# A change to a kernel

A Trainium2 kernel in raw Bass. Each change is traced through the code before it is run; then its result is given, and at the end why.

## The inputs

From the reference program:

~~~python
kernel_name = 'mk_gnn_preln_d2_gnn_r64_f3a61f'
~~~

The reference program's inputs, by name, type and shape:

~~~text
x: float32 [100000, 64]
src: int32 [50000]
dst: int32 [50000]
edge_attr_64: float32 [50000, 64]
edge_type_32: int32 [50000]
L0_gnn_W1: float32 [64, 128]
L0_gnn_b1: float32 [128]
L0_gnn_W2: float32 [128, 64]
L0_gnn_b2: float32 [64]
L1_gnn_relation_weight: float32 [32, 64, 64]
L1_gnn_res_w1: float32 [64, 64]
L1_gnn_res_w2: float32 [64, 64]
~~~

## The kernel

This version passes the check below. Parts that the changes do not touch are left out, as marked.

~~~python
from contextlib import ExitStack
import concourse.bass as bass
from concourse import mybir
ALU = mybir.AluOpType
ACT = mybir.ActivationFunctionType
AX = mybir.AxisListType
F32 = mybir.dt.float32
F16 = mybir.dt.float16
I32 = mybir.dt.int32
P = 128
N = 100000
E = 50000
D = 64
HID = 128
R = 32
EPS = 1e-5
CB = 32
BROWS = P * CB
NB = -(-N // BROWS)
NPAD = NB * BROWS
KN = NB * CB
BW = CB * D
TAIL_P = (N - (NB - 1) * BROWS) // CB
TAIL_SPLIT = TAIL_P // 16 * 16
KE = 392
EFULL = E // KE
ETAIL = E - EFULL * KE
GT = 14
GE = KE // GT
EPAD = P * KE
ESPLIT = 112
MM = 512
KS = 424
# ... lines 34 to 36 left out
RW = 2 * D + 2
MW = D + 1
WW = RW + MW
CQ = MM // D
QROWS = P * CQ
# ... lines 42 to 50 left out
GW = GT * D
def after(eng, sem, value):
    if isinstance(value, int) and value <= 0:
        return
    eng.wait_ge(sem, value)
def known(value, at_least, below):
    return not isinstance(value, int) or at_least <= value < below
class Order:
    def __init__(self, eng, sem):
        self.eng, self.sem, self.n = eng, sem, 0
    def did(self, ins):
        ins.then_inc(self.sem, 1)
        self.n += 1
    def wait(self):
        self.eng.wait_ge(self.sem, self.n)
    def do(self, ins):
        self.did(ins)
        self.wait()
def build(nc, x, src, dst, eattr, etype, w1, b1, w2, b2, relw, rw1, rw2, out):
    with ExitStack() as ctx:
        def sb(name, shape, dt=F32):
            return ctx.enter_context(nc.sbuf_tensor(name, shape, dt))
        def sem(name):
            return ctx.enter_context(nc.semaphore(name))
        def sem2(name):
            return [sem(name + "_even"), sem(name + "_odd")]
        def sems(prefix, names):
            return {k: sem(f"{prefix}_{k}") for k in names.split()}
        g0_t = nc.dram_tensor("g0_by_node", (NPAD, D), F32).ap()
        g1_t = nc.dram_tensor("g1_by_node", (NQ * QROWS, D), F32).ap()
        x1_t = nc.dram_tensor("x1_by_node", (NPAD, D), F32).ap()
# ... lines 82 to 87 left out
        slot_t = nc.dram_tensor("slot_rows", (P * KS, RW), F32).ap()
        edge_t = nc.dram_tensor("edge_rows", (1 + EPAD, MW), F32).ap()
# ... lines 90 to 95 left out
        dsti = sb("dsti", [P, KE + 1], I32)
        dsafe = sb("dsafe", [P, KE], I32)
        meta = sb("meta", [P, KE, 2], I32)
        relf = sb("relf", [P, KE])
        key = sb("key", [P, KE + 1])
        same = sb("same", [P, KE + 1])
        head = sb("head", [P, KE])
        outi = sb("outi", [P, KE], I32)
# ... lines 104 to 109 stand in the diff
        tmp_j = sb("tmp_j", [P, KE], I32)
        lo_key = sb("lo_key", [P, KE])
        hi_key = sb("hi_key", [P, KE])
        pos = sb("pos", [P, KE])
        onesk = sb("onesk", [P, KE])
        cnt = sb("cnt", [P, 6, R])
        cnti = sb("cnti", [P, 2, R], I32)
        rel_no = sb("rel_no", [P, R])
        tile_no = sb("tile_no", [1, KS])
        tile_reli = sb("tile_reli", [1, KS], I32)
# ... lines 120 to 138 left out
        hsum = sb("hsum", [P, MW])
# ... lines 140 to 152 left out
        gbuf = sb("gbuf", [P, 2 * GT * MW])
        rbuf = sb("rbuf", [P, 2 * GT * MW])
        ebuf = sb("ebuf", [P, 9 * GW])
        chain = sb("chain", [P, 6 * MM])
# ... lines 157 to 163 stand in the diff
                n *= k
            words = buffer[:, at:at + (n + 1) // 2] if dt == F16 else buffer[:, at:at + n]
            words = words if dt == F32 else words.bitcast(dt)
            if len(shape) == 1:
                return words
            if len(shape) == 2:
                return words.rearrange("p (a b) -> p a b", b=shape[1])
            return words.rearrange("p (a b c) -> p a b c", b=shape[1], c=shape[2])
# ... lines 172 to 175 left out
        zero = part(arena, 10 * BW, [ZW])
        zero_slots = part(arena, 6 * BW, [ZW])
        iota_i = part(arena, 10 * BW + ZW, [KN], I32)
        eidi = part(arena, 10 * BW + ZW + KN, [KE], I32)
        rows_e = part(rbuf, 0, [2, GT, MW])
        rows_g = part(gbuf, 0, [2, GT, MW])
# ... lines 182 to 187 stand in the diff
        slot_ht = part(ebuf, 0, [2, GS, P])
        slot_z = part(ebuf, 2 * GS * P, [2, GS, D])
        slot_th = part(ebuf, 3 * GS * P, [2, GS, D])
        slot_q = part(ebuf, 4 * GS * P, [2, GS, D])
# ... lines 192 to 195 left out
        def slot(k):
            return arena[:, k * BW:(k + 1) * BW]
        def eslot(k, n=1):
            return ebuf[:, k * GW:(k + n) * GW]
        def cols(ap):
            return ap.rearrange("p (c f) -> p c f", f=D)
        def bank(k, n=1):
            return banks[:, k:k + n, :].rearrange("p a b -> p (a b)")
        def wide(ap, c, f=D):
            return ap.unsqueeze(2).to_broadcast([P, c, f])
        def b2_over(c):
            return b2_sb[:].unsqueeze(1).to_broadcast([P, c, D])
        filled, loaded, consts = sem("filled"), sem("inputs_loaded"), sem("pool_constants")
        prep, prep_pe, prep_act = sem("prep_steps"), sem("prep_products"), sem("prep_roots")
        zeroed, cleared = sem("zeros_stored"), sem("sums_cleared")
# ... lines 211 to 216 stand in the diff
        Q = sems("quad", "turned at h relu u g1 x1")
        q_g0, q_x, q_g1, q_x1 = (sem2("quad_" + k) for k in ("g0_loaded", "x_loaded", "g1_stored", "x1_stored"))
        B = sems("b", "rows centered square std h turned t o low leaky out")
        b_in, b_h, b_out = sem2("b_x1_loaded"), sem2("b_h_stored"), sem2("b_out_stored")
        e1 = sems("e1", "rows centered square std run head a turned at h relu u g1")
        e1_src = sem("e1_src_idx")
        e1_in, e1_got, e1_sent, e1_kept = (sem2("e1_" + k) for k in ("loaded", "rows_here", "rows_sent", "stored"))
        e2 = sems("e2", "run head rows centered square std h")
        e2_src = sem("e2_src_idx")
        e2_in, e2_got, e2_sent, e2_kept = (sem2("e2_" + k) for k in ("loaded", "rows_here", "rows_sent", "stored"))
        sort = sem("sort_steps")
        c = sems("perm", "tmp hf")
        c_meta = sem("perm_meta")
        c_ef, c_hd, c_sent = (sem2("perm_" + k) for k in ("features", "hd_loaded", "sent"))
        rel = sems("rel", "idx turned ht tr z th q att")
        rel_in, rel_got, rel_sent = ([sem(f"rel_{k}_{n}") for n in range(SB)] for k in ("loaded", "rows_here", "sent"))
        edges_in, soft, soft_pe, soft_exp = sem("edges_loaded"), sem("softmax_steps"), sem("softmax_rows"), sem("weights_ready")
        f = sems("f", "weighted run head rows two turned t o low leaky half out")
        f_in, f_sent = sem2("f_loaded"), sem2("f_sent")
        fix_in = sem("fix_loaded")
        fix = sems("fix", "ve act pe sent")
        for s, steps, first in ((A, 6, 0), (B, 5, 0), (e1, 8, 0), (e2, 9, 4)):
            s["steps"], s["first"] = steps, first
        at_step = {}
# ... lines 241 to 246 stand in the diff
        def row_steps(s, n, k):
            return s["steps"] * n + s["first"] + k
        def over_groups(eng, step):
            step(0, 0, 0)
            step(1, 1, 0)
# ... lines 252 to 265 stand in the diff
            with eng.Fori(1, NGS // SB) as i:
                for s in range(SB):
                    step(SB * i + s, s, s % 2, i)
            for j in range(NGS // SB * SB, NGS):
                step(j, j % SB, j % 2, j // SB)
        def over_perm(eng, step):
            whole = ETAIL // GT
            s0 = GE - 1 - whole
            assert s0 % 2 == 0
            step(0, 0, 0, "none")
            step(1, 1, 0, "none")
            with eng.Fori(1, s0 // 2) as i:
                step(2 * i, 0, i, "none")
                step(2 * i + 1, 1, i, "none")
# ... lines 280 to 289 left out
        def rows(table, b, parts=P, first=0):
            if isinstance(b, int):
                at = b * BROWS + first * CB
# ... lines 293 to 296 left out
        def move_block(eng, dram, here, b, signal, store):
            parts = [(0, P)]
            if isinstance(b, int) and b == NB - 1 and dram.shape[0] == N:
                parts = [(0, TAIL_SPLIT), (TAIL_SPLIT, TAIL_P)]
            for lo, hi in parts:
                there, mine = rows(dram, b, hi - lo, lo), here[lo:hi, :]
                eng.dma_start(there if store else mine, mine if store else there).then_inc(signal, 16)
        def all_landed(eng, signals, counts):
            for q in range(2):
                eng.wait_ge(signals[q], counts[q] if isinstance(counts, list) else counts)
        @block.sync
        def _(sp):
# ... lines 309 to 337 left out
            sp.dma_start(pads, zero[0:(EPAD - E) // 2, 0:2 * MW]).then_inc(zeroed, 16)
            rest = x1_t[NQ * QROWS:NPAD, :].rearrange("(p c) f -> p (c f)", p=P)
            sp.dma_start(rest, zero[:, 0:(NPAD - NQ * QROWS) // P * D]).then_inc(zeroed, 16)
            sp.wait_ge(zeroed, 16 * 2)
# ... lines 342 to 347 left out
            def keep_quad(n, q):
                sp.wait_ge(Q["x1"], 2 * (n + 1))
                sp.dma_start(quad_rows(g1_t, n), quad_buffer(2 + q)).then_inc(q_g1[q], 16)
                sp.dma_start(quad_rows(x1_t, n), quad_buffer(6 + q)).then_inc(q_x1[q], 16)
            def quad(n, q):
                if known(n, 2, NQ):
                    keep_quad(n - 2, q)
                if isinstance(n, int) and n == NQ - 1:
                    for lo, hi in ((0, Q_TAIL_P // 16 * 16), (Q_TAIL_P // 16 * 16, Q_TAIL_P)):
                        at = n * QROWS
# ... lines 358 to 361 left out
            def step_a(b, q, u):
# ... lines 363 to 369 left out
                        sp.sem_inc(waits_over["sp"], 1)
# ... lines 371 to 373 left out
                sp.wait_ge(A["g"], b + 1)
# ... lines 375 to 392 left out
            def step_e1(g, q, u):
# ... lines 394 to 402 left out
                sp.wait_ge(e1["a"], g + 1)
                sp.dma_start(group(a_t, g), eslot(5 + q)).then_inc(e1_kept[q], 16)
                if known(g, 0, G_QUADS):
                    quad(n + 1, 1)
                if isinstance(g, int) and g == G_QUADS:
# ... lines 408 to 411 left out
            over_both(sp, step_e1)
            all_landed(sp, q_x1, ALL_QUADS)
            all_landed(sp, e1_kept, 16 * (GE // 2))
# ... lines 415 to 448 stand in the diff
                sp.dma_start(eslot(2 + q), group(g1d_t, g)).then_inc(e2_in[q], 16)
# ... lines 450 to 464 stand in the diff
                step_e2(2 * i, 0, i)
                step_e2(2 * i + 1, 1, i)
# ... lines 467 to 473 stand in the diff
                g = GE - 1 - s
                after(sp, c["tmp"], s - 1)
                sp.sem_inc(waits_over["sp"], 1)
                sp.dma_start(eslot(q), group(hd_t, g)).then_inc(c_hd[q], 16)
                after(sp, c_sent[q], 16 * GT * u)
                for lo, hi in ((0, ESPLIT), (ESPLIT, EFULL)):
                    sp.dma_start(perm_rows[lo:hi, q, :, 0:D], by_edge[lo:hi, bass.ds(g * GT, GT), :]).then_inc(c_ef[q], 16)
                if kind == "whole":
                    sp.dma_start(perm_rows[EFULL:P, q, :, 0:D],
                                 eattr[bass.ds(g * GT + EFULL * KE, GT), :].unsqueeze(0)).then_inc(c_ef[q], 16)
# ... lines 484 to 488 left out
            def load_slots(j, s, q, u):
                after(sp, rel_sent[s], 16 * GS * u)
                by_lane = slot_t.rearrange("(l s) w -> l s w", l=P)
                sp.dma_start(slot_w[:, s, :, 0:RW], by_lane[:, bass.ds(j * GS, GS), :]).then_inc(rel_in[s], 16)
# ... lines 493 to 507 left out
        def _(dve):
            v = nc.vector
            tt, ts, stt = v.tensor_tensor, v.tensor_scalar, v.scalar_tensor_tensor
            def link(ins, signal, n):
                ins.then_inc(signal, 1)
                dve.wait_ge(signal, n)
# ... lines 514 to 542 left out
            def hot(t, k):
                after(dve, hot_used, t - 3)
                ts(lo_hot[:, k % 4, :], iota_h[:, 0:P], lo_key[:, bass.ds(t, 1)], None,
                   ALU.is_equal).then_inc(hot_made, 1)
                ts(hi_hot[:, k % 4, :], iota_h, hi_key[:, bass.ds(t, 1)], None,
                   ALU.is_equal).then_inc(hot_made, 1)
# ... lines 549 to 589 left out
            at_step["fix degrees"] = o.n
            dve.wait_ge(prep_act, 2)
            o.do(v.reciprocal(fix_s[:, 7:8], fix_s[:, 6:7]))
            def centre(s, n, st, c, xin, xc):
                link(v.tensor_reduce(st[:, 0, :], cols(xin), AX.X, ALU.add), s["rows"], row_steps(s, n, 1))
                link(ts(st[:, 1, :], st[:, 0, :], 1.0 / D, None, ALU.mult), s["rows"], row_steps(s, n, 2))
                tt(cols(xc), cols(xin), wide(st[:, 1, :], c), ALU.subtract).then_inc(s["centered"], 1)
            def deviation(s, n, st, sq):
                dve.wait_ge(s["square"], n + 1)
                link(v.tensor_reduce(st[:, 5, :], cols(sq), AX.X, ALU.add), s["rows"], row_steps(s, n, 3))
                ts(st[:, 2, :], st[:, 5, :], 1.0 / D, EPS, ALU.mult, ALU.add).then_inc(s["rows"], 1)
                dve.wait_ge(s["std"], n + 1)
# ... lines 602 to 607 stand in the diff
                after(dve, q_x1[q], 16 * u)
                link(tt(quad_buffer(6 + q), quad_buffer(2 + q), quad_buffer(4 + q), ALU.add), Q["x1"], 2 * n + 1)
                tt(cols(quad_buffer(6 + q)), cols(quad_buffer(6 + q)), b2_over(CQ), ALU.add).then_inc(Q["x1"], 1)
            def step_a(b, q, u):
                st = stat[:, q]
                dve.wait_ge(a_in[q], 16 * (u + 1) + (16 if isinstance(b, int) and b == NB - 1 else 0))
                centre(A, b, st, CB, slot(q), slot(2 + q))
                if known(b, 2, NB):
                    quad(2 * b - 4, 0, b - 2)
                deviation(A, b, st, slot(4 + q))
# ... lines 618 to 623 stand in the diff
                step_a(b, b % 2, b // 2)
            with dve.Fori(2, NB // 2) as i:
# ... lines 626 to 641 stand in the diff
                dve.wait_ge(cleared, n)
            clear(2)
            def step_e1(g, q, u):
                n = 2 * (NB - 1) + 2 * g
                dve.wait_ge(e1_in[q], 16 * (u + 1))
                centre(e1, g, estat[:], GT, eslot(q), eslot(2))
                if known(g, 0, G_QUADS + 1):
                    quad(n - 2, 0, NB - 2 + g)
                deviation(e1, g, estat[:], eslot(3))
# ... lines 651 to 657 stand in the diff
                link(tt(cols(eslot(5 + q)), rows_e[:, q, :, 0:D], wide(dinv_e[:, bass.ds(g * GT, GT)], GT), ALU.mult),
                     e1["rows"], row_steps(e1, g, 8))
                tt(eslot(5 + q), eslot(5 + q), eslot(4), ALU.add).then_inc(e1["a"], 1)
                if known(g, 0, G_QUADS + 1):
                    quad(n - 1, 1, NB - 2 + g)
# ... lines 663 to 670 stand in the diff
            o.do(v.tensor_copy(cnti[:, 0, :], totals))
            o.do(ts(cnti[:, 1, :], cnti[:, 0, :], P - 1, None, ALU.add))
            o.do(ts(cnti[:, 0, :], cnti[:, 1, :], 7, None, ALU.logical_shift_right))
            o.do(v.tensor_copy(cnt[:, 1, :], cnti[:, 0, :]))
            o.do(v.tensor_tensor_scan(out=cnt[:, 2, :], data0=onesk[:, 0:R], data1=cnt[:, 1, :],
                                      initial=0.0, op0=ALU.mult, op1=ALU.add))
            o.do(tt(cnt[:, 3, :], cnt[:, 2, :], cnt[:, 1, :], ALU.subtract))
            at_step["totals read"] = o.n + 1
            o.do(stt(out=cnt[:, 5, :], in0=cnt[:, 3, :], scalar=float(P), in1=before, op0=ALU.mult, op1=ALU.add))
            o.do(ts(cnt[:, 4, :], cnt[:, 5, :], -1.0, None, ALU.add))
            def place(r, done):
                dve.wait_ge(sort, done)
                link(ts(tmp_b[:, 0:KE], relf[:], rel_no[:, bass.ds(r, 1)], None, ALU.is_equal), sort, done + 1)
                link(v.tensor_tensor_scan(out=tmp_a[:, 0:KE], data0=onesk[:], data1=tmp_b[:, 0:KE],
                                          initial=cnt[:, 4, bass.ds(r, 1)], op0=ALU.mult, op1=ALU.add), sort, done + 2)
                link(tt(tmp_a[:, 0:KE], tmp_a[:, 0:KE], tmp_b[:, 0:KE], ALU.mult), sort, done + 3)
                tt(pos[:], pos[:], tmp_a[:, 0:KE], ALU.add).then_inc(sort, 1)
            for r in range(GE, R):
# ... lines 689 to 691 left out
            def e1_keep(g, q, u, c):
                n, w = 2 * g + c, 8 - 2 * c
                dve.wait_ge(e1["u"], n + 1)
                if c == 0:
                    after(dve, e1_sent[q], 16 * GT * u)
# ... lines 697 to 703 stand in the diff
                dve.wait_ge(B["low"], n + 1)
# ... lines 705 to 732 stand in the diff
            fo = Order(dve, fix["ve"])
            def fix_norm(n, xin):
                fo.do(v.tensor_reduce(fix_s[:, 8:9], xin[:], AX.X, ALU.add))
# ... lines 736 to 738 left out
                fo.do(v.tensor_reduce(fix_s[:, 8:9], fix_q[:], AX.X, ALU.add))
                fo.do(ts(fix_s[:, 9:10], fix_s[:, 8:9], 1.0 / D, EPS, ALU.mult, ALU.add))
                at_step[f"variance {n}"] = fo.n
                dve.wait_ge(fix["act"], 3 * n + 1)
# ... lines 743 to 749 stand in the diff
            fo.do(ts(fix_s[:, 8:9], fix_s[:, 11:12], fix_s[:, 7:8], fix_s[:, 7:8], ALU.mult, ALU.mult))
            fo.do(ts(fix_c[:], fix_c[:], 0.0, fix_s[:, 8:9], ALU.max, ALU.mult))
            fo.do(tt(fix_two[:, 0:D], fix_c[:], fix_sum[:, 0:D], ALU.add))
            at_step["fix a"] = fo.n
            dve.wait_ge(fix["pe"], 4)
            fo.did(ts(fix_g1[:], bank(3)[:, 0:D], fix_s[:, 7:8], None, ALU.mult))
            at_step["fix 0"] = fo.n
            assert fo.n == FIX_1_STEPS, fo.n
            v.memset(zero_slots, 0.0).then_inc(cleared, 1)
# ... lines 759 to 765 stand in the diff
                dve.wait_ge(e2["run"], GT * (g + 1))
                x1 = eslot(4 + q)
                link(tt(cols(x1), rows_e[:, q, :, 0:D], cols(eslot(2 + q)), ALU.add), e2["rows"], 9 * g + 1)
                link(tt(cols(x1), cols(x1), wide(dinv_e[:, bass.ds(g * GT, GT)], GT), ALU.mult), e2["rows"], 9 * g + 2)
                link(tt(x1, x1, eslot(q), ALU.add), e2["rows"], 9 * g + 3)
                link(tt(cols(x1), cols(x1), b2_over(GT), ALU.add), e2["rows"], 9 * g + 4)
                centre(e2, g, estat[:], GT, x1, eslot(2 + q))
                place(g, placed + 4 * g)
                deviation(e2, g, estat[:], eslot(8))
# ... lines 775 to 781 stand in the diff
            fo.do(tt(fix_x1[:], fix_sum[:, 0:D], fix_x[:], ALU.add))
            fo.do(tt(fix_x1[:], fix_x1[:], b2_sb[:], ALU.add))
            fix_norm(1, fix_x1)
            fo.did(ts(fix_h[:], fix_c[:], 0.0, fix_s[:, 11:12], ALU.max, ALU.mult))
            at_step["fix 1"] = fo.n
            o = Order(dve, sort)
            o.n = placed + 4 * GE
# ... lines 789 to 796 stand in the diff
            o.do(v.memset(goes_on[:, KE - 1:KE], 1.0))
            o.do(ts(ends[:], goes_on[:], -1.0, 1.0, ALU.mult, ALU.add))
            dve.wait_ge(fix["sent"], 64)
            def step_perm(s, q, u, kind):
# ... lines 801 to 804 left out
                link(tt(cols(eslot(2)), cols(eslot(q)), wide(ends[:, bass.ds(g * GT, GT)], GT), ALU.mult), c["tmp"], s + 1)
                after(dve, c_sent[q], 16 * GT * u)
                for j in range(GT):
                    k = GT - 1 - j
                    if j:
                        later = perm_rows[:, q, k + 1, D + 2:RW]
# ... lines 811 to 813 left out
                    stt(out=perm_rows[:, q, k, D + 2:RW], in0=later, scalar=goes_on[:, bass.ds(g * GT + k, 1)],
                        in1=cols(eslot(2))[:, k, :], op0=ALU.mult, op1=ALU.add).then_inc(c["hf"], 1)
# ... lines 816 to 823 left out
            def rel_work(j, s, q, u):
# ... lines 825 to 834 left out
                v.tensor_reduce(slot_w[:, s, :, WW - 1], slot_q[:, q], AX.X, ALU.add).then_inc(rel["att"], 1)
# ... lines 836 to 865 left out
            def f_post(g, q, u, c):
                n, w = 4 * g + c, min(4, GT - 4 * c)
                at = slice(4 * c, 4 * c + w)
# ... lines 869 to 871 left out
                leaky = part(chain, (4 + c % 2) * MM, [MM])[:, 0:w * P].rearrange("p (k f) -> p k f", f=P)
                low = part(chain, (2 + c % 2) * MM, [MM])[:, 0:w * P].rearrange("p (k f) -> p k f", f=P)
                o_ps = bank(2 + c % 2)[:, 0:w * P].rearrange("p (k f) -> p k f", f=P)
                link(tt(leaky, o_ps, low, ALU.max), f["leaky"], n + 1)
                link(tt(halves[:, c % 2, 0:w, :], leaky[:, :, 0:D], leaky[:, :, D:P], ALU.add), f["half"], n + 1)
                tt(cols(eslot(7 + q))[:, at, :], halves[:, c % 2, 0:w, :], cols(eslot(2 + q))[:, at, :],
                   ALU.add).then_inc(f["out"], 1)
# ... lines 879 to 885 stand in the diff
                    link(tt(cols(eslot(6)), rows_e[:, q, :, 0:D], wide(rden[:, 1, :], GT), ALU.mult), f["rows"], 3 * g + 3)
                    dve.wait_ge(f_in[q], 32 * (u + 1))
                    after(dve, f["turned"], 4 * g)
                    two = eslot(4, 2).rearrange("p (k f) -> p k f", f=P)
                    tt(two[:, :, 0:D], cols(eslot(q)), cols(eslot(6)), ALU.add).then_inc(f["two"], 1)
                    tt(two[:, :, D:P], cols(eslot(q)), cols(eslot(6)), ALU.mult).then_inc(f["two"], 1)
# ... lines 892 to 897 left out
            dve.wait_ge(f["head"], KE)
            fo.do(tt(fix_sum[:], bank(0)[:, 0:MW], hsum[:], ALU.add))
# ... lines 900 to 911 left out
        def _(pool):
# ... lines 913 to 925 left out
            def gather(to, table, idx, signal):
                pool.indirect_dma_start(out=to, out_offset=None, in_=table[:, :],
                                        in_offset=bass.IndirectOffsetOnAxis(ap=idx, axis=0)).then_inc(signal, 16)
            pool.wait_ge(prep, at_step["safe destinations"])
# ... lines 930 to 933 left out
            def get_x(g, q, u):
                after(pool, x_kept[q], 16 * u)
                alone()
                pool.tensor_copy(src_idx[:, q, :], dsafe[:, bass.ds(g * GT, GT)]).then_inc(x_idx, 1)
                pool.wait_ge(x_idx, g + 1)
                alone()
                for k in range(GT):
                    if k == GT // 2 and known(g, 1, GE):
                        keep_x(g - 1, 1 - q, u - (1 - q))
                    gather(cols(eslot(q))[:, k, :], x, src_idx[:, q, k:k + 1], x_got[q])
            over_groups(pool, get_x)
            keep_x(GE - 1, 1, GE // 2 - 1)
# ... lines 946 to 952 stand in the diff
            def send(table, phase, sent, g, q, of):
                pool.wait_ge(out_idx_ready, phase * GE + g + 1)
                alone()
                for k in range(GT):
                    scatter(table, out_idx[:, q, k:k + 1], cols(of)[:, k, :], N - 1, sent[q])
            def send_fix(n, table, row):
                pool.wait_ge(fix["ve"], at_step[f"fix {n}"])
                scatter(table, fix_i[:, 0:1], row[:], N - 1, fix["sent"])
            over_groups(pool, lambda g, q, u: get(e1, e1_src, e1_got, g0_t, g, q, u))
            all_landed(pool, q_g1, ALL_QUADS)
            def send_g1(g, q, u):
                pool.wait_ge(e1["g1"], 2 * (g + 1))
                send(g1_t, 0, e1_sent, g, q, eslot(7 + q))
# ... lines 966 to 969 left out
            def send_e2(g, q, u):
                pool.wait_ge(e2["h"], g + 1)
# ... lines 972 to 1015 left out
            all_landed(pool, b_out, [STORES[0] + 16, STORES[1]])
# ... lines 1017 to 1021 left out
            all_landed(pool, f_sent, ALL)
            pool.wait_ge(fix["sent"], 80)
        @block.scalar
        def _(act):
            copy, activation = nc.scalar.copy, nc.scalar.activation
            act.wait_ge(deg_read, 1)
# ... lines 1028 to 1034 stand in the diff
                act.wait_ge(s["rows"], row_steps(s, n, 4))
                activation(st[:, 3, :], st[:, 2, :], ACT.Sqrt).then_inc(s["std"], 1)
            act.wait_ge(prep, at_step["edge degrees"])
            activation(tmp_b[:, 0:KE], tmp_a[:, 0:KE], ACT.Sqrt).then_inc(prep_act, 1)
            act.wait_ge(prep, at_step["fix degrees"])
            activation(fix_s[:, 6:7], fix_s[:, 5:6], ACT.Sqrt).then_inc(prep_act, 1)
            def index(ring, of, g, q, signal):
                copy(ring[:, q, :], of[:, bass.ds(g * GT, GT)]).then_inc(signal, 1)
            def quad_turned(n, q):
                act.wait_ge(Q["turned"], n + 1)
                after(act, Q["h"], n - 1)
                copy(part(chain, q * MM, [MM]), bank(q)).then_inc(Q["at"], 1)
# ... lines 1047 to 1095 left out
            def e1_turn(g, c):
                n, w = 2 * g + c, (4 - c) * P
                act.wait_ge(e1["turned"], n + 1)
                after(act, e1["h"], n - 1)
                copy(part(chain, c * MM, [MM])[:, 0:w], bank(0)[:, 0:w]).then_inc(e1["at"], 1)
            def e1_relu(g, c):
                n, w = 2 * g + c, (4 - c) * P
                act.wait_ge(e1["h"], n + 1)
                after(act, e1["u"], n - 1)
                activation(part(chain, 2 * MM + c * 2 * MM, [2, MM])[:, :, 0:w], banks[:, 2:4, 0:w], ACT.Relu,
                           bias=b1_sb[:, 0:1]).then_inc(e1["relu"], 1)
            def b_turn(b, z):
                n = 4 * b + z
                act.wait_ge(B["turned"], n + 1)
                after(act, B["o"], n - 1)
                copy(part(arena, 10 * BW + z % 2 * MM, [MM]), bank((1, 7)[z % 2])).then_inc(B["t"], 1)
            def b_low(b, z):
                n = 4 * b + z
                act.wait_ge(B["o"], n + 1)
                after(act, B["leaky"], n - 1)
                nc.scalar.mul(part(arena, 10 * BW + (2 + z % 2) * MM, [MM]), bank(4 + z % 2), 0.01).then_inc(B["low"], 1)
            def step_b(g, q, u):
                after(act, e1_sent[q], 16 * GT * u)
                index(out_idx, outi, g, q, out_idx_ready)
                two, three = known(g, 1, NB + 1), known(g, 0, NB)
                for name, c in (("b_turn", 0), ("e_turn", 0), ("b_turn", 1), ("b_low", 0), ("e_relu", 0), ("b_turn", 2),
                                ("b_low", 1), ("square", 0), ("e_turn", 1), ("b_turn", 3), ("b_low", 2), ("root", 0),
                                ("e_relu", 1), ("b_low", 3)):
                    if name == "e_turn":
                        e1_turn(g, c)
                    if name == "e_relu":
                        e1_relu(g, c)
                    if name == "b_turn" and two:
                        b_turn(g - 1, c)
# ... lines 1130 to 1136 stand in the diff
            act.wait_ge(fix["ve"], at_step["variance 0"])
            activation(fix_s[:, 10:11], fix_s[:, 9:10], ACT.Sqrt).then_inc(fix["act"], 1)
            act.wait_ge(fix["pe"], 2)
# ... lines 1140 to 1142 left out
            all_landed(act, e1_sent, ALL)
            def step_e2(g, q, u):
# ... lines 1145 to 1149 left out
                square(e2, g, eslot(2 + q), eslot(8))
# ... lines 1151 to 1159 left out
            act.wait_ge(fix["ve"], at_step["variance 1"])
            activation(fix_s[:, 10:11], fix_s[:, 9:10], ACT.Sqrt).then_inc(fix["act"], 1)
            all_landed(act, e2_sent, ALL)
            act.wait_ge(sort, at_step["slot rows"])
            def step_perm(s, q, u, kind):
                g = GE - 1 - s
                after(act, c_sent[q], 16 * GT * u)
                copy(perm_rows.bitcast(I32)[:, q, :, D:D + 2], meta[:, bass.ds(g * GT, GT), :]).then_inc(c_meta, 1)
# ... lines 1168 to 1183 left out
            act.wait_ge(soft, at_step["exponents"])
            activation(tmp_a[:, 0:KE], tmp_b[:, 0:KE], ACT.Exp).then_inc(soft_exp, 1)
            act.wait_ge(soft_exp, 1)
# ... lines 1187 to 1193 stand in the diff
                               scale=tmp_a[:, bass.ds(t, 1)]).then_inc(f["weighted"], 1)
            def f_turned(g, c):
# ... lines 1196 to 1199 left out
            def f_low(g, c):
                n, w = 4 * g + c, min(4, GT - 4 * c) * P
                act.wait_ge(f["o"], n + 1)
                after(act, f["leaky"], n - 1)
# ... lines 1204 to 1229 left out
        def _(pe):
# ... lines 1231 to 1247 left out
            pe.wait_ge(prep, at_step["first keys"])
# ... lines 1249 to 1251 left out
            pe.wait_ge(prep, at_step["carry"])
            matmul(bank(0)[:, 0:1], carry[:], fix_s[:, 2:3], start=True, stop=True).then_inc(prep_pe, 1)
            pe.wait_ge(prep, at_step["fix degrees"])
# ... lines 1255 to 1257 left out
            def output(to, hid, tiles):
                for k in range(tiles):
                    at = k % 2 * MM + k // 2 * P
# ... lines 1261 to 1272 left out
            def quad(n, q, u):
                if known(n, 0, NQ - 1):
                    quad_turn(n + 1, 1 - q, u + q)
                pe.wait_ge(Q["at"], n + 1)
# ... lines 1277 to 1283 left out
            with pe.Fori(2, NQ // 2 - 1) as i:
                quad(2 * i, 0, i)
                quad(2 * i + 1, 1, i)
            quad(NQ - 2, 0, NQ // 2 - 1)
            quad(NQ - 1, 1, NQ // 2 - 1)
            quad_output(NQ - 1, 1)
            pe.wait_ge(Q["g1"], NQ)
            pe.wait_ge(sort, at_step["counts"])
            matmul(bank(1)[:, 0:R], ones[:], cnt[:, 0, :], start=True, stop=True)
            matmul(bank(1)[:, R:2 * R], upper[:], cnt[:, 0, :], start=True, stop=True).then_inc(prep_pe, 1)
            pe.wait_ge(sort, at_step["totals read"])
            def e1_turn(g, q, u, c):
                n, pairs = 2 * g + c, 4 - c
                pe.wait_ge(e1_in[q], 16 * (GE // 2 + u + 1))
                after(pe, e1["at"], n)
                for k in range(pairs):
                    at = (8 * c + 2 * k) * D
                    ins = transpose(bank(0)[:, k * P:(k + 1) * P], eslot(5 + q)[:, at:at + P], ident[:])
                ins.then_inc(e1["turned"], 1)
            def e1_hidden(g, c):
                n = 2 * g + c
                pe.wait_ge(e1["at"], n + 1)
                after(pe, e1["relu"], n)
                hidden(2, part(chain, c * MM, [MM]), (4 - c) * P).then_inc(e1["h"], 1)
            def e1_output(g, c):
                n = 2 * g + c
                pe.wait_ge(e1["relu"], n + 1)
                after(pe, e1["g1"], n)
                output(6, part(chain, 2 * MM + c * 2 * MM, [2 * MM]), 8 - 2 * c).then_inc(e1["u"], 1)
            def b_turn(b, q, z):
                n = 4 * b + z
                pe.wait_ge(B["h"], b + 1)
                after(pe, B["t"], n - 1)
                for k in range(4):
                    at = (8 * z + 2 * k) * D
                    ins = transpose(bank((1, 7)[z % 2])[:, k * P:(k + 1) * P], slot(6 + q)[:, at:at + P], ident[:])
                ins.then_inc(B["turned"], 1)
            def b_residual(b, z):
                n = 4 * b + z
                pe.wait_ge(B["t"], n + 1)
                after(pe, B["leaky"], n - 1)
                t = part(arena, 10 * BW + z % 2 * MM, [MM])
                for k in range(4):
                    at = slice(k * P, (k + 1) * P)
                    ins = matmul(bank(4 + z % 2)[:, at], t[:, at], res1_sb[:], start=True, stop=True)
                ins.then_inc(B["o"], 1)
            def step_b(g, q, u):
                two = known(g, 1, NB + 1)
                for name, k in (("b_turn", 0), ("e_turn", 0), ("b_turn", 1), ("b_res", 0), ("e_hidden", 0), ("b_turn", 2),
                                ("b_res", 1), ("e_output", 0), ("e_turn", 1), ("b_turn", 3), ("b_res", 2),
                                ("e_hidden", 1), ("b_res", 3), ("e_output", 1)):
                    if name == "e_turn":
                        e1_turn(g, q, u, k)
                    if name == "e_hidden":
                        e1_hidden(g, k)
                    if name == "e_output":
                        e1_output(g, k)
                    if name == "b_turn" and two:
                        b_turn(g - 1, 1 - q, k)
                    if name == "b_res" and two:
                        b_residual(g - 1, k)
            over_both(pe, step_b)
            def carried(s, width, n):
                pe.wait_ge(s["run"], KE)
# ... lines 1348 to 1350 left out
            pe.wait_ge(fix["ve"], at_step["fix a"])
# ... lines 1352 to 1373 left out
            pe.wait_ge(sort, at_step["tiles"])
# ... lines 1375 to 1381 left out
            pe.wait_ge(soft, at_step["last segments"])
# ... lines 1383 to 1385 left out
            def f_turn(g, c):
# ... lines 1387 to 1389 left out
                for k in range(min(4, GT - 4 * c)):
                    at = (4 * c + k) * P
                    ins = transpose(bank(c % 2)[:, k * P:(k + 1) * P], eslot(4, 2)[:, at:at + P], ident[:])
                ins.then_inc(f["turned"], 1)
            def f_residual(g, c):
# ... lines 1395 to 1397 left out
                for k in range(min(4, GT - 4 * c)):
                    at = slice(k * P, (k + 1) * P)
# ... lines 1400 to 1410 left out
            pe.wait_ge(fix["ve"], at_step["fix operands"])
# ... lines 1412 to 1430 left out
~~~

## The check

Each version is built for the chip and then run in the instruction-level simulator with its race detector on. The run must end, and the outputs must be finite and agree with the reference within bounds. A version can fail by a data race, a semaphore race, a deadlock, NaN or inf, wrong values, a read of memory that it has not written, or a refusal by the build. The simulator fills memory that was never written with NaN and refuses most reads of bytes that still belong to an earlier tile.

## Change 1, to the kernel above

~~~diff
--- before.py
+++ after.py
@@ -104,6 +104,7 @@
         slot_row = sb("slot_row", [P, KE], I32)
         dinv_e = sb("dinv_e", [P, KE])
         dinv2_e = sb("dinv2_e", [P, KE])
+        head_part = sb("head_part", [P, D])
         tmp_a = sb("tmp_a", [P, KE + 1])
         tmp_b = sb("tmp_b", [P, KE + 1])
         tmp_i = sb("tmp_i", [P, KE], I32)
@@ -157,7 +158,7 @@
         halves = sb("halves", [P, 2, 4, D])
         arena = sb("arena", [P, KE * MW])
         banks = ctx.enter_context(nc.psum_tensor("banks", [P, 8, MM], F32))
-        ZW = KS * RW // 16
+        ZW = KS * RW // (GE - 2)
         def part(buffer, at, shape, dt=F32):
             n = 1
             for k in shape:
@@ -182,6 +183,7 @@
         perm_rows = part(arena, 0, [2, GT, RW])
         slot_w = part(arena, 2 * GT * RW, [SB, GS, WW])
         srci = part(ebuf, 3 * GW, [KE], I32)
+        count_tmp = part(ebuf, 6 * GW, [KE])
         dinv = part(ebuf, 2 * GW, [KN])
         rel_sb = part(arena, 2 * GT * RW + SB * GS * WW, [R, P])
         tile_rel = part(ebuf, 3 * GW, [2, KS])
@@ -211,6 +213,7 @@
         waits_over = {e: sem("waits_over_" + e) for e in ("pool", "sp", "dve")}
         x_idx, x_got, x_kept = sem("xd_idx"), sem2("xd_here"), sem2("xd_stored")
         hot_made, hot_used, deg_read = sem("one_hots_made"), sem("one_hots_used"), sem("degree_read")
+        rel_counted = sem("relations_counted")
         deg_root, out_idx_ready = sem("degree_root"), sem("out_idx_ready")
         A = sems("a", "rows centered square std g")
         a_in, a_g0 = sem2("a_x_loaded"), sem2("a_g0_stored")
@@ -241,6 +244,7 @@
         ALL = 16 * GT * (GE // 2)
         ALL_QUADS = 16 * (NQ // 2)
         STORES = [16 * (NB // 2 + 1), 16 * (NB // 2)]
+        B_X1 = [0, 1, 4, 5]
         FIX_1_STEPS = 13
         N_LOADS = 9 + 3 + 9
         block = ctx.enter_context(nc.Block())
@@ -252,14 +256,14 @@
             with eng.Fori(1, GE // 2) as i:
                 step(2 * i, 0, i)
                 step(2 * i + 1, 1, i)
-        def over_both(eng, step):
-            step(0, 0, 0)
-            step(1, 1, 0)
-            with eng.Fori(1, NB // 2) as i:
-                step(2 * i, 0, i)
-                step(2 * i + 1, 1, i)
+        def over_both(eng, step, unroll=2):
+            for g in range(unroll):
+                step(g, g, 0)
+            with eng.Fori(1, (NB - 1) // unroll) as i:
+                for k in range(unroll):
+                    step(unroll * i + k, k, i)
             for g in range(NB - 1, GE):
-                step(g, g % 2, g // 2)
+                step(g, g % unroll, g // unroll)
         def over_slots(step, eng):
             for j in range(SB):
                 step(j, j, j % 2, 0)
@@ -415,34 +419,37 @@
             def load_a_rows(g, q):
                 after(sp, e1["turned"], 2 * (g - 1))
                 sp.dma_start(eslot(5 + q), group(a_t, g)).then_inc(e1_in[q], 16)
-            def load_b(b, q):
-                after(sp, B["out"], 4 * (b - 1))
-                move_block(sp, x1_t, slot(q), b, b_in[q], store=False)
+            def load_b(b, buffer):
+                after(sp, B["out"], 4 * (b - 3))
+                move_block(sp, x1_t, slot(B_X1[buffer]), b, b_in[buffer % 2], store=False)
             def keep_g1(g, q):
                 sp.wait_ge(e1["g1"], 2 * (g + 1))
                 sp.dma_start(group(g1d_t, g), eslot(7 + q)).then_inc(e1_kept[q], 16)
-            def step_b(g, q, u):
+            def step_b(g, buffer, u):
+                q = g % 2 if isinstance(g, int) else buffer % 2
                 if known(g, 0, GE - 1):
                     load_a_rows(g + 1, 1 - q)
+                if known(g, 0, NB - 1):
+                    load_b(g + 1, (buffer + 1) % 4)
                 if known(g, 1, GE):
                     keep_g1(g - 1, 1 - q)
                 if known(g, 0, NB):
                     sp.wait_ge(B["h"], g + 1)
                     move_block(sp, h_t, slot(6 + q), g, b_h[q], store=True)
-                if known(g, 0, NB - 1):
-                    load_b(g + 1, 1 - q)
                 if known(g, 1, NB + 1):
                     sp.wait_ge(B["out"], 4 * g)
                     move_block(sp, out, slot(9 - q), g - 1, b_out[1 - q], store=True)
             load_a_rows(0, 0)
             load_b(0, 0)
-            over_both(sp, step_b)
+            over_both(sp, step_b, 4)
             keep_g1(GE - 1, 1)
             all_landed(sp, e1_kept, 32 * (GE // 2))
             sp.wait_ge(fix["ve"], FIX_1_STEPS)
-            sp.wait_ge(cleared, 3)
             sp.dma_start(rel_sb[0:D, :, 0:D], relw.rearrange("r d e -> d r e")).then_inc(loaded, 16)
             sp.dma_start(rel_sb[D:P, :, D:P], relw.rearrange("r d e -> d r e")).then_inc(loaded, 16)
+            sp.wait_ge(cleared, 4)
+            lanes = slot_t.rearrange("(l s) w -> l (s w)", l=P)
+            assert ZW * (GE - 2) == KS * RW
             def load_e2(g, q):
                 after(sp, e2["h"], g - 1)
                 sp.dma_start(eslot(q), group(xd_t, g)).then_inc(e2_in[q], 16)
@@ -450,15 +457,13 @@
             def step_e2(g, q, u):
                 if known(g, 1, GE - 1):
                     load_e2(g + 1, 1 - q)
+                if known(g, 0, GE - 2):
+                    sp.dma_start(lanes[:, bass.ds(g * ZW, ZW)], zero_slots).then_inc(zeroed, 16)
                 sp.wait_ge(e2["h"], g + 1)
                 sp.dma_start(group(x1d_t, g), eslot(4 + q)).then_inc(e2_kept[q], 16)
                 sp.dma_start(group(hd_t, g), eslot(6 + q)).then_inc(e2_kept[q], 16)
             load_e2(0, 0)
             load_e2(1, 1)
-            sp.wait_ge(cleared, 4)
-            lanes = slot_t.rearrange("(l s) w -> l (s w)", l=P)
-            for k in range(16):
-                sp.dma_start(lanes[:, k * ZW:(k + 1) * ZW], zero_slots).then_inc(zeroed, 16)
             step_e2(0, 0, 0)
             step_e2(1, 1, 0)
             with sp.Fori(1, GE // 2 - 1) as i:
@@ -467,7 +472,7 @@
             step_e2(GE - 2, 0, GE // 2 - 1)
             step_e2(GE - 1, 1, GE // 2 - 1)
             all_landed(sp, e2_kept, 32 * (GE // 2))
-            sp.wait_ge(zeroed, 16 * 18)
+            sp.wait_ge(zeroed, 16 * (2 + GE - 2))
             sp.wait_ge(fix["sent"], 48)
             by_edge = eattr[0:EFULL * KE, :].rearrange("(p t) f -> p t f", t=KE)
             def load_perm(s, q, u, kind):
@@ -602,6 +607,11 @@
                 link(v.reciprocal(st[:, 4, :], st[:, 3, :]), s["rows"], row_steps(s, n, 5))
             def relu_times(to, xc, factor, c):
                 return stt(out=cols(to), in0=cols(xc), scalar=0.0, in1=wide(factor, c), op0=ALU.max, op1=ALU.mult)
+            def count_edges(r):
+                if known(r, 1, R):
+                    dve.wait_ge(rel_counted, r)
+                ts(count_tmp, relf[:], rel_no[:, bass.ds(r, 1)], None, ALU.is_equal, ALU.add,
+                   accum_out=cnt[:, 0, bass.ds(r, 1)]).then_inc(rel_counted, 1)
             def quad(n, q, u):
                 dve.wait_ge(Q["g1"], n + 1)
                 dve.wait_ge(q_x[q], 16 * (u + 1) + (16 if isinstance(n, int) and n == NQ - 1 else 0))
@@ -618,6 +628,7 @@
                 link(tt(st[:, 5, :], st[:, 4, :], dinv[:, bass.ds(b * CB, CB)], ALU.mult), A["rows"], row_steps(A, b, 6))
                 after(dve, a_g0[q], 16 * u)
                 relu_times(slot(6 + q), slot(2 + q), st[:, 5, :], CB).then_inc(A["g"], 1)
+                count_edges(b)
                 if known(b, 2, NB):
                     quad(2 * b - 3, 1, b - 2)
             for b in range(4):
@@ -626,16 +637,27 @@
                 step_a(2 * i, 0, i)
                 step_a(2 * i + 1, 1, i)
             step_a(NB - 1, 0, NB // 2)
-            def sum_group(s, g, q, width):
+            def run_group(s, g, q, width):
                 for k in range(GT):
                     t = g * GT + k
                     former = rows_e[:, q, k - 1, 0:width] if k else rows_e[:, 1 - q, GT - 1, 0:width]
                     after(dve, s["run"], t)
                     stt(out=rows_e[:, q, k, 0:width], in0=former, scalar=same[:, bass.ds(t, 1)],
                         in1=rows_g[:, q, k, 0:width], op0=ALU.mult, op1=ALU.add).then_inc(s["run"], 1)
-                    after(dve, s["head"], t)
-                    stt(out=hsum[:, 0:width], in0=rows_g[:, q, k, 0:width], scalar=head[:, bass.ds(t, 1)],
-                        in1=hsum[:, 0:width], op0=ALU.mult, op1=ALU.add).then_inc(s["head"], 1)
+            def sum_group(s, g, q):
+                masked = cols(eslot(8))
+                after(dve, s["head"], 3 * g)
+                link(tt(masked, rows_g[:, q, :, 0:D], wide(head[:, bass.ds(g * GT, GT)], GT), ALU.mult), s["head"], 3 * g + 1)
+                link(v.tensor_reduce(head_part[:], masked.rearrange("p k f -> p f k"), AX.X, ALU.add), s["head"], 3 * g + 2)
+                tt(hsum[:, 0:D], hsum[:, 0:D], head_part[:], ALU.add).then_inc(s["head"], 1)
+                run_group(s, g, q, D)
+            def sum_weighted(g, q):
+                for k in range(GT):
+                    t = g * GT + k
+                    after(dve, f["head"], t)
+                    stt(out=hsum[:], in0=rows_g[:, q, k, :], scalar=head[:, bass.ds(t, 1)], in1=hsum[:],
+                        op0=ALU.mult, op1=ALU.add).then_inc(f["head"], 1)
+                run_group(f, g, q, MW)
             def clear(n):
                 v.memset(rows_e[:, 1, GT - 1, :], 0.0).then_inc(cleared, 1)
                 v.memset(hsum[:], 0.0).then_inc(cleared, 1)
@@ -651,7 +673,7 @@
                 link(tt(estat[:, 5, :], estat[:, 4, :], dinv2_e[:, bass.ds(g * GT, GT)], ALU.mult), e1["rows"], row_steps(e1, g, 6))
                 relu_times(eslot(4), eslot(2), estat[:, 5, :], GT).then_inc(e1["rows"], 1)
                 dve.wait_ge(e1_got[q], 16 * GT * (u + 1))
-                sum_group(e1, g, q, D)
+                sum_group(e1, g, q)
                 dve.wait_ge(e1["rows"], row_steps(e1, g, 7))
                 dve.wait_ge(e1["run"], GT * (g + 1))
                 after(dve, e1_kept[q], 16 * u)
@@ -663,8 +685,9 @@
             over_both(dve, step_e1)
             o = Order(dve, sort)
             o.do(ts(pos[:], relf[:], float(R), float(SLOT_SKIP), ALU.is_equal, ALU.mult))
-            for r in range(R):
-                o.do(ts(tmp_a[:, 0:KE], relf[:], float(r), None, ALU.is_equal, ALU.add, accum_out=cnt[:, 0, r:r + 1]))
+            for r in range(NB, R):
+                count_edges(r)
+            dve.wait_ge(rel_counted, R)
             at_step["counts"] = o.n
             dve.wait_ge(prep_pe, 3)
             totals, before = bank(1)[:, 0:R], bank(1)[:, R:2 * R]
@@ -697,7 +720,7 @@
                     after(dve, e1_kept[q], 16 * (GE // 2 + u))
                 tt(cols(eslot(7 + q))[:, 8 * c:8 * c + w, :], cols(bank(6)[:, 0:w * D]),
                    wide(dinv_e[:, bass.ds(g * GT + 8 * c, w)], w), ALU.mult).then_inc(e1["g1"], 1)
-            def quad_b(b, q, u, z):
+            def quad_b(b, q, u, z, x1):
                 n = 4 * b + z
                 at = slice(8 * z, 8 * z + 8)
                 low, leaky = part(arena, 10 * BW + (2 + z % 2) * MM, [MM]), part(arena, 11 * BW + z % 2 * MM, [MM])
@@ -705,28 +728,30 @@
                 if z == 0:
                     after(dve, b_out[q], 16 * u)
                 link(tt(leaky, bank(4 + z % 2), low, ALU.max), B["leaky"], n + 1)
-                tt(cols(slot(8 + q))[:, at, :], cols(leaky), cols(slot(q))[:, at, :], ALU.add).then_inc(B["out"], 1)
-            def step_b(g, q, u):
+                tt(cols(slot(8 + q))[:, at, :], cols(leaky), cols(x1)[:, at, :], ALU.add).then_inc(B["out"], 1)
+            def step_b(g, buffer, u4):
+                q, u = buffer % 2, 2 * u4 + buffer // 2
+                x1, x1_before = slot(B_X1[buffer]), slot(B_X1[(buffer - 1) % 4])
                 st = stat[:, q]
                 before = (g - 1, 1 - q, u - (1 - q))
                 if known(g, 0, NB):
                     dve.wait_ge(b_in[q], 16 * (u + 1))
-                    centre(B, g, st, CB, slot(q), slot(2 + q))
+                    centre(B, g, st, CB, x1, slot(2))
                 if known(g, 1, GE):
                     e1_keep(*before, 1)
                 if known(g, 1, NB + 1):
-                    quad_b(*before, 0)
-                    quad_b(*before, 1)
+                    quad_b(*before, 0, x1_before)
+                    quad_b(*before, 1, x1_before)
                 if known(g, 0, NB):
-                    deviation(B, g, st, slot(4 + q))
+                    deviation(B, g, st, slot(3))
                     after(dve, b_h[q], 16 * u)
-                    relu_times(slot(6 + q), slot(2 + q), st[:, 4, :], CB).then_inc(B["h"], 1)
+                    relu_times(slot(6 + q), slot(2), st[:, 4, :], CB).then_inc(B["h"], 1)
                 if known(g, 1, NB + 1):
-                    quad_b(*before, 2)
+                    quad_b(*before, 2, x1_before)
                 e1_keep(g, q, u, 0)
                 if known(g, 1, NB + 1):
-                    quad_b(*before, 3)
-            over_both(dve, step_b)
+                    quad_b(*before, 3, x1_before)
+            over_both(dve, step_b, 4)
             e1_keep(GE - 1, 1, GE // 2 - 1, 1)
             dve.wait_ge(B["square"], NB)
             v.memset(rel_sb, 0.0).then_inc(cleared, 1)
@@ -743,7 +768,7 @@
                 fo.do(v.reciprocal(fix_s[:, 11:12], fix_s[:, 10:11]))
             dve.wait_ge(fix_in, 16)
             dve.wait_ge(fix["pe"], 1)
-            dve.wait_ge(e1["head"], KE)
+            dve.wait_ge(e1["head"], 3 * GE)
             fo.did(tt(fix_sum[:, 0:D], bank(0)[:, 0:D], hsum[:, 0:D], ALU.add))
             fix_norm(0, fix_x)
             fo.do(ts(fix_sum[:, 0:D], fix_sum[:, 0:D], fix_s[:, 7:8], None, ALU.mult))
@@ -759,7 +784,7 @@
             clear(6)
             def step_e2(g, q, u):
                 dve.wait_ge(e2_got[q], 16 * GT * (u + 1))
-                sum_group(e2, g, q, D)
+                sum_group(e2, g, q)
                 dve.wait_ge(e2_in[q], 32 * (u + 1))
                 after(dve, e2_kept[q], 32 * u)
                 after(dve, e2_sent[q], 16 * GT * u)
@@ -775,7 +800,7 @@
                 relu_times(eslot(6 + q), eslot(2 + q), estat[:, 4, :], GT).then_inc(e2["h"], 1)
             over_groups(dve, step_e2)
             dve.wait_ge(fix["pe"], 5)
-            dve.wait_ge(e2["head"], KE)
+            dve.wait_ge(e2["head"], 3 * GE)
             fo.do(tt(fix_sum[:, 0:D], bank(0)[:, 0:D], hsum[:, 0:D], ALU.add))
             fo.do(tt(fix_sum[:, 0:D], fix_sum[:, 0:D], fix_g1[:], ALU.add))
             fo.do(ts(fix_sum[:, 0:D], fix_sum[:, 0:D], fix_s[:, 7:8], None, ALU.mult))
@@ -789,8 +814,8 @@
             o.wait()
             o.do(v.tensor_copy(tmp_i[:], pos[:]))
             o.did(ts(tmp_j[:], tmp_i[:], P - 1, None, ALU.bitwise_and))
-            o.do(ts(dsafe[:], tmp_i[:], 7, None, ALU.logical_shift_right))
-            o.did(stt(out=slot_row[:], in0=tmp_j[:], scalar=float(KS), in1=dsafe[:], op0=ALU.mult, op1=ALU.add))
+            o.do(ts(tmp_a[:, 0:KE].bitcast(I32), tmp_i[:], 7, None, ALU.logical_shift_right))
+            o.did(stt(out=slot_row[:], in0=tmp_j[:], scalar=float(KS), in1=tmp_a[:, 0:KE].bitcast(I32), op0=ALU.mult, op1=ALU.add))
             at_step["slot rows"] = o.n
             goes_on, ends = lo_key, hi_key
             o.did(v.tensor_copy(goes_on[:, 0:KE - 1], same[:, 1:KE]))
@@ -879,7 +904,7 @@
             def step_f(g, q, u):
                 if known(g, 0, GE):
                     dve.wait_ge(f["weighted"], GT * (g + 1))
-                    sum_group(f, g, q, MW)
+                    sum_weighted(g, q)
                     dve.wait_ge(f["run"], GT * (g + 1))
                     link(ts(rden[:, 0, :], rows_e[:, q, :, D], TINY, None, ALU.max), f["rows"], 3 * g + 1)
                     link(v.reciprocal(rden[:, 1, :], rden[:, 0, :]), f["rows"], 3 * g + 2)
@@ -946,7 +971,7 @@
             all_landed(pool, a_g0, STORES)
             def get(s, idx_ready, sems_got, table, g, q, u):
                 pool.wait_ge(idx_ready, g + 1)
-                after(pool, s["head"], GT * (g - 1))
+                after(pool, s["run"], GT * (g - 1))
                 alone()
                 for k in range(GT):
                     gather(rows_g[:, q, k, 0:D], table, src_idx[:, q, k:k + 1], sems_got[q])
@@ -1028,7 +1053,7 @@
             activation(degs[:, 1, :], degs[:, 0, :], ACT.Sqrt).then_inc(deg_root, 1)
             def square(s, n, xc, sq):
                 act.wait_ge(s["centered"], n + 1)
-                buffers = 2 if s is A or s is B else 1
+                buffers = 2 if s is A else 1
                 after(act, s["rows"], row_steps(s, n - buffers, 3))
                 activation(sq, xc, ACT.Square).then_inc(s["square"], 1)
             def root(s, n, st):
@@ -1130,7 +1155,7 @@
                     if name == "b_low" and two:
                         b_low(g - 1, c)
                     if name == "square" and three:
-                        square(B, g, slot(2 + q), slot(4 + q))
+                        square(B, g, slot(2), slot(3))
                     if name == "root" and three:
                         root(B, g, stat[:, q])
             over_both(act, step_b)
@@ -1187,7 +1212,7 @@
             all_landed(act, c_sent, ALL)
             edge_rows = arena[:].rearrange("p (t w) -> p t w", w=MW)
             def weigh(g, q):
-                after(act, f["head"], GT * (g - 1))
+                after(act, f["run"], GT * (g - 1))
                 for k in range(GT):
                     t = g * GT + k
                     activation(rows_g[:, q, k, :], edge_rows[:, bass.ds(t, 1), :].rearrange("p a w -> p (a w)"), ACT.Copy,
~~~

### Trace

1. The diff in order.
- New `head_part` [P, D], 256 B per partition.
- `ZW` goes from `KS * RW // 16` = 3445 to 55120/26 = 2120; this moves `iota_i` and `eidi`.
- `count_tmp` is placed at ebuf word 6*GW, 392 words.
- New semaphore `rel_counted`; new list `B_X1`.
- `over_both` takes `unroll`.
- SP: B loads use four buffers; `cleared` 3 is no longer awaited; zero stores move into `step_e2`; `zeroed` target is 28*16.
- DVE: `count_edges` runs in `step_a` and after e1. `sum_group` becomes masked multiply, reduce, add, then `run_group`. `sum_weighted` keeps the f form.
- B uses slot(2) and slot(3) singly, with x1 in slots 0, 1, 4, 5.
- `head` waits become 3*GE. The shift result goes to tmp_a instead of `dsafe`.
- Pool `get` and ACT `weigh` wait on `run`. ACT `square` for B uses one buffer.

2. Zero stores. 2120*26 = 55120 = KS*RW, so the new assert holds. `step_e2` issues for g = 0, 1 statically and g = 2..25 in `Fori(1, GE // 2 - 1)`, while 26 and 27 are excluded: 26 stores. With the two early ones, 28*16 = `16 * (2 + GE - 2)`. `zero[0:88, 0:130]` still fits in 2120 words. `sp.wait_ge(cleared, 4)` stands before the loop, so the source is set before it is read.

3. Is the rel_sb DMA unordered against `v.memset(rel_sb, 0.0)` now that `wait_ge(cleared, 3)` is gone? SP still waits for fix["ve"] = 13. All 13 are DVE instructions issued after the memset, most with a wait between them. The Trainium skill's PSUM page calls the VectorE queue strict FIFO. The earlier code also let Pool wait on `head` alone to cover the `run` read issued just before it on DVE. This closes.

4. `over_both` with unroll 4: static g = 0..3, Fori i = 1..5 gives g = 4..23, tail 24..27. With 2: (25-1)//2 = 12, as before. DVE computes u = 2*u4 + buffer//2; g = 6 gives buffer 2, u4 1, u 3, which is right. For g = 24, buffer 0, u 12.

5. B loads. Block b goes to buffer b%4, last held by b-4. `quad_b` for b-4 is finished at B["out"] = 4*(b-3), exactly the awaited value: b = 5 waits 8, meaning blocks 0 and 1 are done. Can two loads be open on one `b_in[q]`? Load g+1 is issued after SP awaited B["h"] >= g in step g-1. That puts DVE past its wait for load g-1, so no two are confused.

6. B single buffers. ACT `square(B, n)` waits for `centered` n+1 and rows step 3 of n-1, so slot(3) was read. `centre` for g+1 overwrites slot(2) after `deviation` awaited `square` g+1 and, behind `centre`'s own two linked waits, after the relu read it. Closed.

7. Summation. `link` runs to head 3g+1 and 3g+2, then the add makes 3g+3; the next group waits 3g; the final wait is 84 = 3*28. Pool waits `run` GT*(g-1): the masked read of rows_g was issued and awaited before those runs, so the buffer is free.

8. `masked` is eslot(8). In e2, `square` writes eslot(8) only after `centered`, which follows the linked reduce, and `deviation` awaits `square`. That is sound inside the loop. For e2 g = 0, the last occupant is g1 of group 27, which `keep_g1(GE - 1, 1)` stores from eslot(8), q = 1. DVE now writes eslot(8) after `e2_got`, before its `e2_in` wait. Earlier the first write there came after `e2_in`, hence after SP's `all_landed(sp, e1_kept, ...)`. Some Pool and fix lines are left out, so whether another wait covers this stays open.

9. `count_edges` in A. `count_tmp` occupies ebuf words 5376..5768. `dinv` is 1792..2592, `srci` 2688..3080 and the x gathers 0..1792, so they do not meet. Each count waits `rel_counted` r before rewriting the scratch. r = 0..24 are done in `step_a`, 25..31 later, and `dve.wait_ge(rel_counted, R)` collects 32.

10. The later seven counts. Which tile is word 6*GW? eslot(6) starts at 6*896 = 5376, the same address. In e1 the result row block is eslot(5 + q), which for q = 1 is eslot(6). Group 27, the last, has q = 1. DVE ends it with `tt(eslot(5 + q), eslot(5 + q), eslot(4), ALU.add).then_inc(e1["a"], 1)`, bringing e1["a"] to 28. SP then passes `sp.wait_ge(e1["a"], g + 1)` and issues `sp.dma_start(group(a_t, g), eslot(5 + q)).then_inc(e1_kept[q], 16)`, reading eslot(6).

11. What does DVE wait for before writing there again? `after(dve, e1_kept[q], 16 * u)` in group 27 has u = 13: it covers 13 stores on the odd semaphore (groups 1..25), not the fourteenth. Quads stop at g = G_QUADS: A takes 46 of the 98, and e1 the remaining 52 over g = 0..25, so none adds a wait at g = 27. After `over_both(dve, step_e1)` come `Order(dve, sort)`, the `pos` instruction with its own wait, and `count_edges(25)`, whose only wait is `rel_counted` >= 25, already met by DVE itself. Its `ts(count_tmp, ...)` writes words 5376..5768 while the store of group 27 may still be reading them. The earlier code wrote this elementwise result to tmp_a, so it had no such meeting.

12. Could the store be finished anyway? One small DVE instruction stands between; the DMA page gives about 2 µs fixed cost per DMA, so the write lands inside the store's time. Nothing orders them in any case. Stored 0/1 flags could also corrupt a_t.

13. The other side is open too. SP, once e1_kept is full, runs step_b(0): `load_a_rows(1, 1)` writes eslot(6), and its wait value 2*(1-1) = 0 is skipped by `after`. Nothing there awaits `rel_counted`, so the load may meet counts 25..31 as well.

14. tmp_a at the slot-row step is scratch free after the `place` calls, and the shift is linked by `o.do`. No fault seen. For space, 256 B more is small and the total cannot be formed from the printed lines.

15. Weighing. The scratch alias in steps 10 and 11 is unordered on every schedule and is met at the end of e1, before the possible eslot(8) meeting of step 8. Expected: the race detector reports DVE writing `count_tmp` against SP's store of eslot(6) for group 27.

Verdict before the run: it fails with a data race (chance of passing: 5 in 100).

### Result

The version read memory that it had not written, or went out of bounds.

~~~text
RuntimeError: Attempt to read data for sbuf tensor cnt (id: 32) accessed memory that's partially uninitialized
~~~

## Trying a fix

The message says that `cnt` was read while part of it was unwritten. The printed first reader is PE: `matmul(bank(1)[:, 0:R], ones[:], cnt[:, 0, :], ...)` behind `pe.wait_ge(sort, at_step["counts"])`. The change took the counts off `sort`: only the `pos` instruction precedes `at_step["counts"] = o.n`, so that value fell from 33 to 1. Counts 0..24 come from `step_a`; 25..31 follow `pos` and signal only `rel_counted`. `dve.wait_ge(rel_counted, R)` holds DVE, not PE, which can read columns 25..31 unwritten. PE has to wait for `rel_counted` at R; a wait at the reader keeps the early counts. Steps 10, 11 and 13 found `count_tmp` unordered against `eslot(6)`, so the seven late counts return to `tmp_a`. Step 8's `eslot(8)` gets a DVE wait for both `e1_kept` totals.

~~~diff
--- before.py
+++ after.py
@@ -608,8 +608,8 @@
             def relu_times(to, xc, factor, c):
                 return stt(out=cols(to), in0=cols(xc), scalar=0.0, in1=wide(factor, c), op0=ALU.max, op1=ALU.mult)
-            def count_edges(r):
+            def count_edges(r, scratch):
                 if known(r, 1, R):
                     dve.wait_ge(rel_counted, r)
-                ts(count_tmp, relf[:], rel_no[:, bass.ds(r, 1)], None, ALU.is_equal, ALU.add,
+                ts(scratch, relf[:], rel_no[:, bass.ds(r, 1)], None, ALU.is_equal, ALU.add,
                    accum_out=cnt[:, 0, bass.ds(r, 1)]).then_inc(rel_counted, 1)
             def quad(n, q, u):
@@ -629,5 +629,5 @@
                 after(dve, a_g0[q], 16 * u)
                 relu_times(slot(6 + q), slot(2 + q), st[:, 5, :], CB).then_inc(A["g"], 1)
-                count_edges(b)
+                count_edges(b, count_tmp)
                 if known(b, 2, NB):
                     quad(2 * b - 3, 1, b - 2)
@@ -687,5 +687,5 @@
             o.do(ts(pos[:], relf[:], float(R), float(SLOT_SKIP), ALU.is_equal, ALU.mult))
             for r in range(NB, R):
-                count_edges(r)
+                count_edges(r, tmp_a[:, 0:KE])
             dve.wait_ge(rel_counted, R)
             at_step["counts"] = o.n
@@ -783,4 +783,5 @@
             v.memset(zero_slots, 0.0).then_inc(cleared, 1)
             clear(6)
+            all_landed(dve, e1_kept, 32 * (GE // 2))
             def step_e2(g, q, u):
                 dve.wait_ge(e2_got[q], 16 * GT * (u + 1))
@@ -1315,4 +1316,5 @@
             pe.wait_ge(Q["g1"], NQ)
             pe.wait_ge(sort, at_step["counts"])
+            pe.wait_ge(rel_counted, R)
             matmul(bank(1)[:, 0:R], ones[:], cnt[:, 0, :], start=True, stop=True)
             matmul(bank(1)[:, R:2 * R], upper[:], cnt[:, 0, :], start=True, stop=True).then_inc(prep_pe, 1)
~~~

PE now reads `cnt` only after all 32 counts, and every increment of `rel_counted` is counted by its wait. The late counts write `tmp_a`, as the passing version did, clear of the store and load of `eslot(6)`. Each `e1_kept` ends at 28 stores of 16, the total SP already awaits, so the new DVE wait should not deadlock. No buffer grows. The main risk is a fault in the reworked B or e2 phases, hidden until now, or in left-out lines. Chance of passing: 77 in 100.

The patched version passed the check.

The run confirms that the patched version passes; it was not run on a chip. The wait for `rel_counted` at R cures the reported read. The `tmp_a` and `e1_kept` hunks were not tested alone, so neither is proven needed. The `e1_kept` wait may add more order than needed if a left-out line already covers it. It gives up any overlap of the first e2 sums with the last e1 stores. All 32 counts stay early or late as the change placed them.

## Why change 1 failed

The rule comes from the code: a wait covers only the increments that it counts and the work that is ordered before them. Counts 25..31 come after the `pos` instruction, whose increment already met the awaited value of 1. Before the change each count went through `o.do` and raised `sort`, so the awaited value of 33 stood for all 32 column writes. The same `o.do` made DVE wait after each count. With the counts on `rel_counted`, the 32 counts are its only increments in the printed code, one each, so 32 means that every column is written.

A chip would be harmed (not run). The Trainium skill's overview page says that engines synchronize only through semaphores, so the matmuls could take stale columns and give wrong relation totals and slot positions.

The trace in hindsight. Step 9 stopped short. It is right that `dve.wait_ge(rel_counted, R)` collects all 32 counts for DVE, but it never asked who else reads `cnt`. Step 1 also left out that `at_step["counts"]` changes value, though the PE lines that use it are printed.

Steps 10 to 13 stopped at the same seven instructions for their scratch. The address arithmetic holds, and no printed wait orders `count_tmp` against the group 27 store or the load of group 1, but the failing run reported neither race. Step 15 therefore ranked the wrong fault first. In the patched version the late counts write `tmp_a`, so that overlap is gone.

The eslot(8) question left open in step 8 is closed for the SP store in the patched version by `all_landed(dve, e1_kept, 32 * (GE // 2))`. Pool's sends of group 27 read the same tile, and that wait does not cover them; their order rests on left-out lines. No run shows whether the SP store was a fault before.

To carry over. When a change moves instructions from one semaphore to another, recompute every saved step value taken from the old counter, and check each other engine that waits on it against the last write it needs.
